# A change to a kernel

A Trainium2 kernel in Tile. Each change is traced through the code before it is run; then its result is given, and at the end why.

## The inputs

From the reference program:

~~~python
kernel_name = 'mk_adaln_ffn_d2_seqx_r4_e2e80c'
~~~

The reference program's inputs, by name, type and shape:

~~~text
x: float32 [32, 64, 1024]
cond_512: float32 [32, 128]
L0_cond_weights: float32 [4, 64, 64, 3]
L0_cond_biases: float32 [4, 64]
L0_cond_mod_w: float32 [4, 64, 128]
L0_cond_mod_b: float32 [4, 64]
L0_ffn_A: float32 [64, 16, 1024]
L0_ffn_B: float32 [64, 1024, 16]
L0_ffn_Wr: float32 [64, 1024]
L1_cond_weights: float32 [4, 64, 64, 3]
L1_cond_biases: float32 [4, 64]
L1_cond_mod_w: float32 [4, 64, 128]
L1_cond_mod_b: float32 [4, 64]
L1_ffn_qweight: int32 [128, 1024]
L1_ffn_scales: float32 [1024, 1]
L1_ffn_zeros: float32 [1024, 1]
L1_ffn_bias: float32 [1024]
~~~

## The kernel

This version passes the check below. Parts that the changes do not touch are left out, as marked.

~~~python
from contextlib import ExitStack, nullcontext
import concourse.bass as bass
import concourse.tile as tile
from concourse import mybir
from concourse.masks import make_identity
from concourse._compat import with_exitstack
F32 = mybir.dt.float32
I32 = mybir.dt.int32
F32R = mybir.dt.float32r
AF = mybir.ActivationFunctionType
ALU = mybir.AluOpType
AX = mybir.AxisListType
P = 128
C = 64
NL = 4
KT = 3
B = 32
NP = B // 2
L = 1024
HL = L // 2
HQ = HL // 2 + 1
NC = L // P
H = 512
E = 64
R = 16
TOPK = 16
PACK = 8
QW = L + 2
QC = QW // 3
SCALING = 2.0
EPS = 1e-8 * C * KT
LOW = -3.0e38
NT = 7
NB = 9
CHUNKS = ((0, 18), (18, 41), (41, 64))
AW = E + E * R
BITS = 12
RADIX = float(1 << BITS)
YD, YO, YE = HQ, 3 * HQ, 4 * HQ + 1
XD, XE, Y, FW = L + 4, 3 * HQ - 1, YE + 4 * P, 8 * P
O_XE = 2 * XD
O_Y = O_XE + 2 * XE
O_FW = O_Y + 2 * Y
CV = O_FW + 2 * FW
@with_exitstack
def adaln_ffn_kernel(ctx: ExitStack, tc: tile.TileContext, t, out: bass.AP):
    nc = tc.nc
    PS = bass.MemoryType.PSUM
    const = ctx.enter_context(tc.tile_pool(name="const", bufs=1))
    dram = ctx.enter_context(tc.tile_pool(name="dram", bufs=1, space=bass.MemoryType.DRAM))
    wk = ctx.enter_context(tc.tile_pool(name="wk", bufs=2))
    wts = ctx.enter_context(tc.tile_pool(name="wts", bufs=1))
    tok = ctx.enter_context(tc.tile_pool(name="tok", bufs=2))
    tiny = ctx.enter_context(tc.tile_pool(name="tiny", bufs=1))
    cps = ctx.enter_context(tc.tile_pool(name="cps", bufs=3, space=PS))
    mps = ctx.enter_context(tc.tile_pool(name="mps", bufs=1, space=PS))
    fps = ctx.enter_context(tc.tile_pool(name="fps", bufs=4, space=PS))
    halves = [slice(0, C), slice(C, P)]
    def cpst(name):
        return cps.tile([P, H], F32, tag="cps", name=name)
    def mpst(name):
        return mps.tile([P, H], F32, tag="mps", name=name)
    def fpst(name):
        return fps.tile([P, H], F32, tag="fps", name=name)
    ident = const.tile([P, P], F32, name="ident")
    make_identity(nc, ident)
    cv = const.tile([P, CV], F32, name="cv")
    cw = const.tile([P, NL, KT, P], F32, name="cw")
    cu = const.tile([P, KT, P], F32, name="cu")
    tw = const.tile([P, 2, 2, C], F32, name="tw")
    iw = const.tile([P, 6, 2, C], F32, name="iw")
    w3p = const.tile([P, 2, C], F32, name="w3p")
    c0 = const.tile([P, 3, P], F32, name="c0")
    sty0 = const.tile([P, B], F32, name="sty0")
    al0 = const.tile([P, B], F32, name="al0")
    be0 = const.tile([P, B], F32, name="be0")
    al1 = const.tile([P, B], F32, name="al1")
    al2 = const.tile([P, B], F32, name="al2")
    alp = const.tile([P, NL, NP], F32, name="alp")
    bep = const.tile([P, NL, NP], F32, name="bep")
    styp = const.tile([P, NP], F32, name="styp")
    rows = const.tile([B, 2, C], F32, name="rows")
    re = const.tile([P, 2, 2, P], F32, name="re")
    xg = const.tile([P, NP, 2, 8], F32, name="xg")
    eps = const.tile([P, 1], F32, name="eps")
    condT = const.tile([P, B], F32, name="condT")
    x1d = dram.tile([NP, P, 4, L // 4], F32, name="x1d")
    x1e = dram.tile([NP, P, 2, XE], F32, name="x1e")
    hgd = dram.tile([NP, P, L], F32, name="hgd")
    rowd = dram.tile([2, B, 2, C], F32, name="rowd")
    red = dram.tile([2, NP, 2, 2, 2, C], F32, name="red")
    def xdv(n):
        return cv[:, (n % 2) * XD : (n % 2 + 1) * XD]
    def xev(n):
        o = O_XE + (n % 2) * XE
        return cv[:, o : o + XE]
    def yv(n):
        o = O_Y + (n % 2) * Y
        return cv[:, o : o + Y]
    def fwv(n):
        o = O_FW + (n % 2) * FW
        return cv[:, o : o + FW]
    def tokens(tag, name, dt=F32R):
        return tok.tile([P, NC, P], dt, tag=tag, name=name, bufs=1 if tag == "td" else 2)
    def block(k, shape, dt, name):
        return wts.tile(shape, dt, tag=f"w{k}", name=name)
    def high(src, name):
        v = wk.tile([P, H], I32, tag="hi", name=name, bufs=2)[:, : src.shape[1]]
        nc.vector.tensor_scalar(
            v, src.bitcast(I32), BITS, BITS, ALU.logical_shift_right, ALU.logical_shift_left
        )
        return v.bitcast(F32)
    done, tbl, outers = {}, {}, {}
    WHOLE = (0, 1)
    def zeros_once():
        nc.vector.memset(eps, EPS)
        nc.gpsimd.memset(cw.rearrange("p b c d -> p (b c d)"), 0.0)
        nc.gpsimd.memset(cu.rearrange("p c d -> p (c d)"), 0.0)
        for v in (tw, iw):
            nc.gpsimd.memset(v.rearrange("p a b c -> p (a b c)"), 0.0)
        nc.gpsimd.memset(w3p[C:, 1], 0.0)
        nc.gpsimd.memset(re.rearrange("p a b c -> p (a b c)"), 0.0)
        nc.gpsimd.memset(c0.rearrange("p c d -> p (c d)"), 0.0)
    def factors(i, *rooms):
        used = [0 for _ in rooms]
        def tmp(*shape):
            n = 1
            for s in shape:
                n *= s
            k = next(k for k, v in enumerate(rooms) if used[k] + n <= v.shape[1])
            v = rooms[k][:, used[k] : used[k] + n]
            used[k] += n
            if len(shape) == 2:
                v = v.rearrange("p (a b) -> p a b", a=shape[0])
            if len(shape) == 3:
                v = v.rearrange("p (a b c) -> p a b c", a=shape[0], b=shape[1])
            return v
# ... lines 138 to 188 left out
                done["blur"] = nc.gpsimd.tensor_copy(
                    iw[hs, o : o + len(k), o], t0[hs, 1 + k[0] : 2 + k[-1] : 2]
                )
# ... lines 192 to 207 left out
        ps = cpst(f"w2t{i}")
# ... lines 209 to 218 left out
        def bib(l):
            return bi[:, l : l + 1].to_broadcast([P, B])
# ... lines 221 to 232 left out
        for h, hs in enumerate(halves):
# ... lines 234 to 239 left out
            )
        yield
        tm, cst = tmp(B), tmp(B)
        for l, src in ((2, be[:, 1]), (3, tm)):
            ps = mpst(f"cs{i}_{l}")[:, :B]
            for k in range(KT):
                nc.tensor.matmul(ps, cw[:, l, k], src, start=(k == 0), stop=(k == KT - 1))
            dst = tm if l == 2 else cst
            nc.vector.scalar_tensor_tensor(dst, ps, 8.0, al[:, l], ALU.mult, ALU.mult)
            nc.vector.tensor_tensor(dst, dst, be[:, l], ALU.add)
            if l == 2:
                yield
        last_rows(i, 1, cst)
        nc.sync.dma_start(rowd[i], rows)
        yield
    def last_rows(i, k, v):
        ps = mpst(f"rows{i}_{k}")
        nc.tensor.transpose(ps[:B, :C], v[:C], ident[:C, :C])
        nc.scalar.copy(rows[:, k], ps[:B, :C])
        if i == 0:
            ps = fpst(f"rows{i}_{k}b")[:, : 4 * C].rearrange("p (n c) -> p n c", n=4)
            for n in range(4):
                nc.tensor.matmul(
                    ps[:, n],
                    ident[:B, n : n + 1].to_broadcast([B, P]),
                    rows[:, k],
                    start=True,
                    stop=True,
                )
            for p in WHOLE:
                if k == 0:
                    tbl[i, p] = wk.tile([P, 2, 2, C], F32, tag="tbl", name=f"tbl{i}_{p}", bufs=3)
                nc.scalar.copy(tbl[i, p][:, :, k], ps[:, 2 * p : 2 * p + 2])
    def split_weights(raw, w, ks, into, name):
        for k in ks:
            ws = block(k, [P, 3, w], F32R, f"{name}{k}")
            for c in range(0, w, H):
                cs = slice(c, min(c + H, w))
                h = high(raw[k][:, cs], f"{name}h{k}_{c}")
                nc.gpsimd.tensor_tensor(ws[:, 1, cs], raw[k][:, cs], h, ALU.subtract)
                nc.scalar.copy(ws[:, 0, cs], h)
            nc.vector.scalar_tensor_tensor(
                ws[:, 2], ws[:, 1], -RADIX, ws[:, 0], ALU.mult, ALU.add
            )
            into.append(ws)
    def load_a():
        raw = []
        wr = t["wrT"].rearrange("(s q) e -> s q e", q=NC)
        av = t["aT"].rearrange("(s q) f -> s q f", q=NC)
        for n, (a, b) in enumerate(((0, 3), (3, 6), (6, 8))):
            r = block(5 + n, [P, 3, AW], F32, f"araw{n}")
            nc.gpsimd.dma_start(r[:, : b - a, :E], wr[:, a:b])
            nc.gpsimd.dma_start(r[:, : b - a, E:], av[:, a:b])
            raw += [r[:, j] for j in range(b - a)]
        return raw
    def load_b(ks, into):
        for k in ks:
            r = cv[:, k * L : (k + 1) * L]
            nc.sync.dma_start(r, t["bm"][k * P : (k + 1) * P])
            into.append(r)
    def load_q():
        qw = wk.tile([P, L], I32, tag="w4", name="qw", bufs=3)
        nc.sync.dma_start(qw, t["qweight"])
        return qw
    def unpacked(qw):
        wq = []
        for j in range(PACK):
            if j % 3 == 0:
                w = block(j // 3, [P, 3, QW], F32R, f"wq{j}")
            v = w[:, j % 3]
            nc.gpsimd.memset(v[:, 0:1].bitcast(F32), 1.0)
            nc.gpsimd.memset(v[:, 1:2].bitcast(F32), 0.0)
            for c in range(2):
                nib = wk.tile([P, H], I32, tag="hi", name=f"nib{j}_{c}", bufs=2)
# ... lines 314 to 327 left out
    def ends(i, lo, hi, room, behind=()):
# ... lines 329 to 332 left out
        def tmp(w):
            v = room[:, used[0] : used[0] + n * w].rearrange("p (n w) -> p n w", w=w)
            used[0] += n * w
            return v
        def scaled(dst, ps, l):
            a = alp[:, l, lo:hi].unsqueeze(2).to_broadcast([P, n, dst.shape[2]])
            b = bep[:, l, lo:hi].unsqueeze(2).to_broadcast([P, n, dst.shape[2]])
            nc.vector.tensor_tensor(dst, ps, a, ALU.mult)
            eng.tensor_tensor(dst, dst, b, ALU.add)
        def sides(v):
            return v.rearrange("p n (s w) -> p n s w", s=2)
        xe = tmp(14)
# ... lines 345 to 347 left out
        behind = iter(behind)
        def next_behind():
            v = next(behind, None)
            return tc.issue_after(v.ins) if v else nullcontext()
# ... lines 352 to 357 left out
        ps = mpst(f"ye{g}")[:, : n * 10].rearrange("p (n w) -> p n w", w=10)
# ... lines 359 to 367 left out
        ps = mpst(f"ue{g}")[:, : n * 18].rearrange("p (n w) -> p n w", w=18)
# ... lines 369 to 380 left out
        yield
        def blur(dst, v, count):
            m = sides(tmp(2 * count))
            eng.tensor_tensor(dst, v[..., 0:count], v[..., 3 : 3 + count], ALU.add)
            eng.tensor_tensor(m, v[..., 1 : 1 + count], v[..., 2 : 2 + count], ALU.add)
            nc.vector.scalar_tensor_tensor(dst, m, 3.0, dst, ALU.mult, ALU.add)
        ze = tmp(16)
        nc.gpsimd.memset(ze[:, :, 0:1], 0.0)
        nc.gpsimd.memset(ze[:, :, 15:16], 0.0)
        blur(sides(ze[:, :, 1:15]), sides(ue), 7)
        ve = tmp(16)
        nc.gpsimd.memset(ve[:, :, 0:2], 0.0)
        nc.gpsimd.memset(ve[:, :, 14:16], 0.0)
        ps = mpst(f"ve{g}")[:, : n * 12].rearrange("p (n w) -> p n w", w=12)
        for k in range(KT):
            nc.tensor.matmul(
                sides(ps), cw[:, 2, k], sides(ze)[..., k : k + 6], start=(k == 0), stop=(k == KT - 1)
            )
        with next_behind():
            scaled(ve[:, :, 2:14], ps, 2)
        bt = sides(tmp(10))
        blur(bt, sides(ve), 5)
        if i == 1:
            yield
        ps = mpst(f"re{g}")[:, : n * 4].rearrange("p (n w) -> p n w", w=4)
        for k in range(KT):
            nc.tensor.matmul(
                sides(ps), cw[:, 3, k], bt[..., k : k + 3 : 2], start=(k == 0), stop=(k == KT - 1)
            )
        rp = tmp(4)
        with next_behind():
            scaled(rp, ps, 3)
        if i == 1:
            yield
        ps = mpst(f"rt{g}")
        nc.tensor.transpose(ps[: 4 * n, :P], rp.rearrange("p n w -> p (n w)"), ident)
        rt = room[: 4 * n, used[0] : used[0] + P]
        done["re"] = nc.scalar.copy(rt, ps[: 4 * n, :P])
        if lo == 0 and i == 0:
            outers[0] = rt
        for w in range(2):
            nc.sync.dma_start(
                red[i, lo:hi, :, :, 1 - w].rearrange("n s h c -> (n s) h c"),
                rt[w : 4 * n : 2].rearrange("q (h c) -> q h c", h=2),
            )
    def tables(i, p):
        v = tbl[i, p] = wk.tile([P, 2, 2, C], F32, tag="tbl", name=f"tbl{i}_{p}", bufs=3)
        nc.sync.dma_start(
            v.rearrange("p a b c -> p (a b c)"),
            rowd[i, 2 * p : 2 * p + 2].rearrange("a b c -> (a b c)").partition_broadcast(P),
        )
    def outer_outputs(i, p):
        v = re[:, p % 2].rearrange("p h c -> p (h c)")
        for s, row in enumerate((slice(0, 1), slice(P - 1, P))):
            nc.sync.dma_start(v[row], red[i, p, s : s + 1].rearrange("s h v c -> s (h v c)"))
    def composed1(i, p):
        r = wk.tile([P, 2, 2, C], F32, tag="r3", name=f"r3_{i}_{p}", bufs=1)
        for h in range(2):
            n = 2 * p + h
            nc.vector.scalar_tensor_tensor(
                r[:, :, h],
                w3p,
                al2[:, n : n + 1],
                tbl[i, p][:, h, 0].unsqueeze(1).to_broadcast([P, 2, C]),
                ALU.mult,
                ALU.mult,
            )
        ps = (fpst if i == 1 and p > 2 else mpst)(f"g{i}_{p}")
        for k in range(2):
            nc.tensor.matmul(
                ps[:, k * P : (k + 2) * P],
                tw[:, k].rearrange("p a b -> p (a b)"),
                r.rearrange("p a b c -> p (a b c)"),
                start=(k == 0),
                stop=(k == 1),
                skip_group_check=True,
            )
        g = wk.tile([P, 3, 2, C], F32, tag="g", name=f"gs{i}_{p}", bufs=1)
        v = ps[:, : 3 * P].rearrange("p (k h c) -> p k h c", k=3, h=2)
        for h in range(2):
            n = 2 * p + h
            nc.scalar.activation(g[:, :, h], v[:, :, h], AF.Copy, scale=al1[:, n : n + 1])
        return g
    def composed2(i, p, g):
        ps = mpst(f"f{i}_{p}")
# ... lines 466 to 468 left out
        for m, (e, n, k) in enumerate(steps):
            v = gv[:, 0::2] if k == 0 else gv[:, 1:2]
            done["f"] = nc.tensor.matmul(
                pv[:, n : n + 2 - k],
                iw[:, e].rearrange("p a b -> p (a b)"),
                v,
                start=(m == 0),
                stop=(m == len(steps) - 1),
                skip_group_check=True,
            )
        pv = ps.rearrange("p (n h c) -> p n h c", n=4, h=2)
        fw = []
        for h in range(2):
            f = fwv(h)
            once = i == 0 and p == 0
            f8 = f[:, : 8 * C].rearrange("p (k c) -> p k c", c=C)
            nc.scalar.copy(f8[:, 0::2], pv[:, :, h])
            copy = nc.vector.tensor_copy if once else nc.scalar.copy
            copy(f8[:C, 1::2], pv[C:, :, h])
            copy(f8[C:, 1:7:2], pv[:C, 1:, h])
            v = f[:, : 4 * P].rearrange("p (a two b) -> p a two b", two=2, b=P)
            (nc.vector if once else nc.gpsimd).tensor_tensor(
                f[:, 4 * P : 6 * P].rearrange("p (a b) -> p a b", b=P),
                v[:, :, 0],
                v[:, :, 1],
                ALU.add,
            )
            done["sum"] = nc.gpsimd.tensor_tensor(
                f[:, 6 * P :], f[:, : 2 * P], f[:, 2 * P : 4 * P], ALU.add
            )
            fw.append(f)
        return fw
    def clear(i):
        for n in range(2):
            if i == 0:
                nc.gpsimd.memset(xdv(n)[:, 0 : L + 3 : L + 2], 0.0)
            nc.gpsimd.memset(fwv(n)[C:, NT * C : 8 * C], 0.0)
    def clear_y(ys):
        for y in ys:
            nc.gpsimd.memset(y[:, YO : YO + HQ + 1 : HQ], 0.0)
    def load_x(i, n):
        if i == 0:
            xd = xdv(n)
            src = t["x"][n // 2, halves[n % 2], :]
            nc.sync.dma_start(xd[:C, 2 : L + 2], src)
            done["x"] = nc.sync.dma_start(xd[C:, 1 : L + 1], src)
            return xd[:, 2 : L + 3 : 4], xd[:, 0 : L + 1 : 4], xd[:, 4 : L + 1 : 4]
        for f in range(2):
            nc.sync.dma_start(xev(n)[halves[f]], x1e[n // 2, halves[n % 2], f, :])
    def differences(n, mid, before, behind):
        xe = xev(n)
        s = sty0[:, n : n + 1]
        nc.scalar.activation(xe[:, :HQ], mid, AF.Copy, scale=s)
        nc.vector.scalar_tensor_tensor(
            xe[:, 2 * HQ - 1 :], before, s, xe[:, :HQ], ALU.mult, ALU.subtract
        )
        done["xe"] = nc.vector.scalar_tensor_tensor(
            xe[:, HQ : 2 * HQ - 1], behind, s, xe[:, : HQ - 1], ALU.mult, ALU.subtract
        )
    def modulated(n):
        nc.scalar.activation(
            xdv(n)[:, : 3 * P], c0.rearrange("p a b -> p (a b)"), AF.Copy, scale=sty0[:, n : n + 1]
        )
    def first(i, n, y):
        a = al0[:, n : n + 1]
        xe = xev(n)
        w = c0 if i == 0 else xdv(n)[:, : 3 * P].rearrange("p (a b) -> p a b", a=3)
        mid = cpst(f"c{i}_{n}_1")[:, :HQ]
        nc.tensor.matmul(mid, w[:, 1], xe[:, :HQ], start=True, stop=True)
        yt = wk.tile([P, HQ], F32, tag="yt", name=f"yt{i}_{n}", bufs=2)
        nc.scalar.activation(yt, mid, AF.Identity, bias=be0[:, n : n + 1], scale=a)
        yb, yo = y[:, :HQ], y[:, YO : YO + HQ + 1]
        for q, w_, d, o in ((0, HQ, yb, 2 * HQ - 1), (2, HQ - 1, yo[:, 1:HQ], HQ)):
            ps = cpst(f"c{i}_{n}_{q}")[:, :w_]
            done["c"] = nc.tensor.matmul(ps, w[:, q], xe[:, o : o + w_], start=True, stop=True)
            nc.vector.scalar_tensor_tensor(d, ps, a, yt[:, :w_], ALU.mult, ALU.add)
        nc.vector.memset(yb[:C, 0:1], 0.0)
        nc.vector.memset(yb[C:, HQ - 1 : HQ], 0.0)
        d = y[:, YD:YO].rearrange("p (a b) -> p a b", a=2)
        for k in range(2):
            nc.vector.tensor_tensor(d[:, k], yo[:, k : k + HQ], yb, ALU.subtract)
        e = y[:, YE:].rearrange("p (a two b) -> p a two b", a=2, two=2)
        for k in range(2):
            nc.gpsimd.tensor_tensor(
                e[:, :, k], d[:, :, 2 * k : 2 * k + HQ - 2 : 2], d[:, :, 1 : HQ - 1 : 2], ALU.subtract
            )
        return y
    def rest(i, n, y, f):
        p, h = n // 2, n % 2
        whole = i == 0 and p in WHOLE
        key = f"x{i}_{p}"
        if h == 0:
            th = tokens("th", f"th{key}", F32 if whole else F32R)
            toks[key] = [th] if whole else [th, tokens("tl", f"tl{key}")]
        hs = halves[h]
        th = toks[key][0][:, :, hs]
        both = wk.tile([P, 4 * HQ], F32, tag="rt", name=f"rt{i}_{n}", bufs=1)
        def w(k):
            return f[:, k * P : (k + 1) * P]
        d = y[:, YD:YO].rearrange("p (a b) -> p a b", a=2)
        ps = cpst(f"r{i}_{n}_0")
        for j in range(2):
            for k in range(2):
                nc.tensor.matmul(
                    ps[:, j * P : (j + 1) * P],
                    y[:, j + k : j + k + 2 * P - 1 : 2],
# ... lines 575 to 578 left out
        for j in range(2):
            nc.tensor.matmul(
                ps[:, (2 + j) * P : (3 + j) * P],
                d[:, j, 1 : HQ - 1 : 2],
                w(6 + j),
                start=True,
                stop=True,
            )
        m = both[:, H : H + 2 * P]
        done["m"] = nc.vector.tensor_tensor(
            m.rearrange("p (q c) -> p q c", c=C),
            ps[:, 2 * P :].rearrange("p (q c) -> p q c", c=C),
            tbl[i, p][:, h, 1].unsqueeze(1).to_broadcast([P, 4, C]),
            ALU.add,
        )
        nc.vector.tensor_tensor(
            both[:, :H].rearrange("p (i q b) -> p i q b", q=2, i=2),
            ps[:, : 2 * P].rearrange("p (i b) -> p i b", i=2).unsqueeze(2).to_broadcast([P, 2, 2, P]),
            m.rearrange("p (q b) -> p q b", q=2).unsqueeze(1).to_broadcast([P, 2, 2, P]),
            ALU.add,
        )
        ps = (fpst if i == 1 and p > 0 else cpst)(f"r{i}_{n}_1")
        for j in range(4):
            q, k = j % 2, j // 2
            done["r"] = nc.tensor.matmul(
                ps[:, j * P : (j + 1) * P],
                y[:, YE + (2 * q + k) * P : YE + (2 * q + k + 1) * P],
                w(q + 2 * k),
                start=True,
                stop=True,
            )
        def shape(v):
            return v.rearrange("p (k c) -> p k c", c=C)
        if whole:
            done["r0"] = nc.vector.tensor_tensor(th, shape(ps), shape(both[:, :H]), ALU.add)
            return
        nc.vector.tensor_tensor(ps, ps, both[:, :H], ALU.add)
        nc.vector.copy_predicated(
            ps.rearrange("p (j c) -> p j c", j=4)[:, 0::3],
            ident[:, 0 : P : P - 1].bitcast(I32).unsqueeze(2).to_broadcast([P, 2, P]),
            re[:, p % 2, h].unsqueeze(1).to_broadcast([P, 2, P]),
        )
        split(ps, shape, th, toks[key][1][:, :, hs], f"h{i}_{p}_{h}")
        if i == 0 and h == 1:
            scaled_low(toks[key][1])
    def outer(p):
        th = toks[f"x0_{p}"][0]
        for s, row in enumerate((0, P - 1)):
            for v in range(2):
                if p in outers:
                    src = outers[p][4 * p + 2 * s + 1 - v :][:1]
                    src = src.rearrange("a (h c) -> a h c", h=2)
                else:
                    src = red[0, p, s : s + 1, :, v]
                nc.sync.dma_start(
                    th[row : row + 1, (NC - 2) * s + v].rearrange("a (h c) -> a h c", h=2), src
                )
    def split(ps, shape, hi, lo, name):
        h = shape(high(ps, name))
        nc.vector.tensor_tensor(lo, shape(ps), h, ALU.subtract)
        nc.scalar.copy(hi, h)
    def scaled_low(v):
        v = v.rearrange("p a b -> p (a b)")
        nc.scalar.activation(v, v, AF.Copy, scale=RADIX)
    toks = {}
    def crossed(key):
        if key in toks and len(toks[key]) == 2:
            td = tokens("td", f"td{key}")
            done["td"] = nc.gpsimd.tensor_tensor(
                *(v.rearrange("p a b -> p (a b)") for v in (td, *toks[key])), ALU.subtract
            )
            toks[key].append(td)
    def at(k):
        return k ^ 1
    def product(chunk, key, ws, order, limbs, ks=range(NC), first=0, last=NC - 1):
        banks, cols = chunk
        n = len(toks[key])
        for l in limbs:
            if l < n:
                for k in ks:
                    w = ws[k]
                    if n > 1:
                        w = w[:, l]
                    nc.tensor.matmul(
                        banks[l == 2],
                        toks[key][l][:, order(k)],
                        w[:, cols],
                        start=(k == first and l != 1),
                        stop=(k == last and l in (2, min(n, 2) - 1)),
                    )
    Q, D = (0, 1), (2,)
    def layer0(p, ws):
        hs = wk.tile([P, AW], F32, tag="w4", name=f"hs{p}", bufs=3)
        key = f"x0_{p}"
        whole = p in WHOLE
        def joined(col, w, qd):
            dst = hs[:, col : col + w]
            if whole:
                nc.scalar.copy(dst, qd[0])
                return
            nc.scalar.activation(dst, qd[0], AF.Copy, scale=1.0 + 1.0 / RADIX)
            nc.vector.scalar_tensor_tensor(dst, qd[1], -1.0 / RADIX, dst, ALU.mult, ALU.add)
        ga = tiny.tile([P, E], F32, tag="ga", name=f"ga_{p}")
        def gates():
            s0 = hs[:, :E]
            m0 = tiny.tile([P, 8], F32, tag="m0", name=f"m0_{p}")
            m1 = tiny.tile([P, 8], F32, tag="m1", name=f"m1_{p}")
            s1 = tiny.tile([P, E], F32, tag="s1", name=f"s1_{p}")
            s2 = tiny.tile([P, E], F32, tag="s2", name=f"s2_{p}")
# ... lines 688 to 691 left out
            nm = tiny.tile([P, 1], F32, tag="nm", name=f"nm_{p}")
            nc.vector.tensor_scalar_mul(nm, m0[:, 0:1], -1.0)
            ex = tiny.tile([P, E], F32, tag="ex", name=f"ex_{p}")
            nc.scalar.activation(ex, s0, AF.Exp, bias=nm)
            su = tiny.tile([P, 1], F32, tag="su", name=f"su_{p}")
# ... lines 697 to 700 left out
        def gated(c):
            a, b = CHUNKS[c]
            v = hs[:, E + a * R : E + b * R].rearrange("p (e r) -> p e r", r=R)
            g = ga[:, a:b].unsqueeze(2).to_broadcast([P, b - a, R])
            nc.gpsimd.tensor_tensor(v, v, g, ALU.mult)
        def chunk(c):
            a, b = CHUNKS[c]
            w = (b - a) * R + (E if c == 0 else 0)
            col = a * R + (E if c > 0 else 0)
            banks = [fpst(f"h{p}_{c}_{j}")[:, :w] for j in range(1 if whole else 2)]
            return banks, slice(col, col + w)
        def done_with(c, ch):
            product(ch, key, ws, at, D)
            joined(ch[1].start, ch[1].stop - ch[1].start, ch[0])
        if whole:
            three = [chunk(c) for c in range(3)]
            ks = (2, 3, 4, 5, 0, 1, 6, 7) if p == 0 else tuple(range(NC))
            for n, k in enumerate(ks):
                for ch in three:
                    product(ch, key, ws, at, Q, (k,), ks[0], ks[-1])
                if n in (1, 2, 4, 5, 6):
                    yield
            for c, ch in enumerate(three):
                done_with(c, ch)
                if c == 0:
                    gates()
            yield
            for c in range(3):
                gated(c)
            nc.sync.dma_start(hgd[p], hs[:, E:])
            return
        two = []
        for c in range(2):
            two.append(chunk(c))
            product(two[c], key, ws, at, Q)
            yield
        for c in range(2):
            done_with(c, two[c])
# ... lines 739 to 749 left out
    def load_h(p):
        hg = wk.tile([P, L], F32, tag="w4", name=f"hg{p}", bufs=3)
        nc.sync.dma_start(hg, hgd[p])
        return hg
    def turned_h(p, hg):
        whole = p in WHOLE
        key = f"h{p}"
        th = tokens("th", f"th{key}", F32 if whole else F32R)
# ... lines 758 to 766 left out
            def d(v):
                return v[:, ks].rearrange("p a b -> p (a b)")
# ... lines 769 to 775 left out
    def load_residual(p):
        if p in WHOLE:
            v = tokens("tl", f"xres{p}", F32).rearrange("p a b -> p (a b)")
        elif p < NP - 1:
            v = cv[:, O_Y + Y : O_Y + Y + L]
        elif p < NP:
            v = wk.tile([P, L], F32, tag="w4", name="xres", bufs=3)
        else:
            return
        nc.sync.dma_start(v, t["x"][p])
        residual[p] = v
    def layer0b(p, ws):
        whole = p in WHOLE
        key = f"h{p}"
        xres = residual.pop(p)
        x1 = wk.tile([P, L], F32, tag="w4", name=f"x1_{p}", bufs=3)
        x4 = x1.rearrange("p (f j) -> p j f", f=4)
        def banks(c):
            return [fpst(f"o{p}_{c}_{j}") for j in range(1 if whole else 2)]
        def joined(c, qd):
            cs = slice(c * H, (c + 1) * H)
            v = xres[:, cs]
            if not whole:
                nc.vector.scalar_tensor_tensor(v, qd[1], -SCALING / RADIX, v, ALU.mult, ALU.add)
            nc.vector.scalar_tensor_tensor(
                x4[:, c * P : (c + 1) * P],
                qd[0].rearrange("p (j f) -> p j f", f=4),
                SCALING if whole else SCALING * (1.0 + 1.0 / RADIX),
                v.rearrange("p (j f) -> p j f", f=4),
                ALU.mult,
                ALU.add,
            )
# ... lines 808 to 829 left out
        dd = wk.tile([P, 4 * HQ], F32, tag="rt", name=f"dd{p}", bufs=1)
# ... lines 831 to 842 left out
    def load_x1(p):
        if p < NP:
            v = wk.tile([P, L], F32, tag="w4", name=f"xb_{p}", bufs=3)
            nc.sync.dma_start(v, x1d[p].rearrange("p f j -> p (f j)"))
            residual[NP + p] = v
    def with_bias(p, aux):
        if p < NP:
            o = residual[p] = wk.tile([P, L], F32, tag="w4", name=f"o1_{p}", bufs=3)
            nc.gpsimd.tensor_tensor(
                o.rearrange("p (j f) -> p j f", f=4),
                residual.pop(NP + p).rearrange("p (f j) -> p j f", f=4),
                aux[:, 2].rearrange("p (j f) -> p j f", f=4),
                ALU.add,
            )
    def layer1(p, wq, aux):
        o = residual.pop(p)
        for c in range(3):
# ... lines 860 to 862 left out
            for j, half in enumerate(toks[f"x1_{p}"]):
# ... lines 864 to 871 left out
                if j == 0:
                    yield
            if c == 2:
                with_bias(p + 1, aux)
            a = 2 if c == 0 else 0
            cs = slice(c * QC + a - 2, (c + 1) * QC - 2)
            if c == 0:
                nrs = tiny.tile([P, 1], F32, tag="nrs", name=f"nrs{p}")
                nc.vector.tensor_scalar_mul(nrs, ps[:, 0:1], -1.0)
                nc.vector.scalar_tensor_tensor(o, aux[:, 1], nrs, o, ALU.mult, ALU.add)
            s = wk.tile([P, QC], F32, tag="yt", name=f"sc{p}_{c}", bufs=2)[:, : QC - a]
            nc.vector.tensor_tensor(s, ps[:, a:], aux[:, 0, cs], ALU.mult)
            nc.gpsimd.tensor_tensor(o[:, cs], o[:, cs], s, ALU.add)
            yield
        nc.sync.dma_start(out[p], o)
    todo = [(i, p) for i in range(2) for p in range(NP)]
    LAST = NP - 4
    xin, ys, gs, fw = {}, {}, {}, {}
    def load(k, h=None):
        if k < len(todo):
            i, p = todo[k]
            for h in range(2) if h is None else (h,):
                xin.setdefault(k, []).append(load_x(i, 2 * p + h))
    def tables_of(k):
        if k < len(todo):
            tables(*todo[k])
    def outer_of(k):
        if k < len(todo):
            outer_outputs(*todo[k])
    def begin(k):
        if k < len(todo):
            i, p = todo[k]
            for h in range(2):
                if i == 0:
                    differences(2 * p + h, *xin[k][h])
                else:
                    modulated(2 * p + h)
    def compose(k):
        if k < len(todo):
            gs[k] = composed1(*todo[k])
    def conv(k, h, y=None):
        if k < len(todo):
            i, n = todo[k][0], 2 * todo[k][1] + h
            y = yv(n) if y is None else y
            ys.setdefault(k, []).append(first(i, n, y))
            if i == 1:
                load(k + 1, h)
    def weights(k):
        if k < len(todo):
            fw[k] = composed2(*todo[k], gs.pop(k))
    def later(k, h):
        if k < len(todo):
            i, p = todo[k]
            rest(i, 2 * p + h, ys[k][h], fw[k][h])
    def run(g):
        for _ in g:
            pass
    nc.sync.dma_start(condT, t["condT"])
    zeros_once()
    set0 = factors(0, *(block(k, [P, 3 * AW], F32, f"room{k}") for k in range(2)))
    next(set0)
    clear(0)
    room4 = block(4, [P, 3 * AW], F32, "room4")
    y1 = [room4[:, h * Y : (h + 1) * Y] for h in range(2)]
    clear_y([yv(0), yv(1)] + y1)
    load(0)
    with tc.issue_after(done["x"].ins):
        for s, c in enumerate((0, L - 8)):
            nc.sync.dma_start(xg[:, :, s], t["x"][:, :, c : c + 8].rearrange("n p w -> p n w"))
    for _ in range(2):
        next(set0)
    with tc.issue_after(done["blur"].ins):
        begin(0)
        compose(0)
        for h in range(2):
            conv(0, h)
    anchors = [done["xe"]]
    load(1)
    weights(0)
    with tc.issue_after(done["f"].ins):
        next(set0)
    with tc.issue_after(done["sum"].ins):
        araw = load_a()
    with tc.issue_after(done["f"].ins):
        begin(1)
        compose(1)
        for h in range(2):
            conv(1, h, y1[h])
    with tc.issue_after(done["c"].ins):
        run(set0)
    set_ends = ends(0, 0, NP, block(2, [P, 3 * AW], F32, "room2"), anchors)
    for h in range(2):
        next(set_ends)
        later(0, h)
        anchors.append(done["r0"])
    run(set_ends)
    outer(0)
    load(2)
    tables_of(2)
    behind = [done[v].ins for v in ("re", "r0")]
    with ExitStack() as stack:
        for v in behind:
            stack.enter_context(tc.issue_after(v))
        weights(1)
    wa, wb, braw = [], [], []
    for k in range(NP):
        last = k == NP - 1
        ahead = k == len(WHOLE)
        if k + 2 < NP and not ahead:
            begin(k + 2)
        if k + 2 < NP:
            outer_of(k + 2)
        if ahead:
            load(k + 3)
            tables_of(k + 3)
            for h in range(2):
                later(k + 1, h)
                conv(k + 2, h)
            weights(k + 2)
        if last:
            hg = load_h(0)
        main = layer0(k, araw if k in WHOLE else wa)
        next(main)
        if k == 0:
            with ExitStack() as stack:
                for v in behind:
                    stack.enter_context(tc.issue_after(v))
                split_weights(araw, AW, range(5), wa, "wa")
        if k + 3 < NP and not ahead:
            load(k + 3)
            tables_of(k + 3)
        beside = [[] for _ in range(5)]
        if not ahead and not last:
            beside[1] += [(later, k + 1, 0)]
            beside[3] += [(later, k + 1, 1)]
            if k + 2 < NP:
                beside[2] += [(conv, k + 2, 0), (compose, k + 2)]
                beside[4] += [(conv, k + 2, 1)]
        if k == 1:
            kept = wk.tile([P, AW], F32, tag="w4", name="kept", bufs=3)
            nc.scalar.copy(kept, araw[7])
            araw[7] = kept
            beside[1] += [(split_weights, araw, AW, (5,), wa, "wa")]
            beside[3] += [(split_weights, araw, AW, (6,), wa, "wa")]
            beside[4] += [(weights, k + 2)]
        for fs in beside:
            for f, *v in fs:
                f(*v)
            next(main)
        if last:
            load_b(range(5, NC), braw)
            turned_h(0, hg)
        elif k + 1 in WHOLE:
            outer(k + 1)
        if k + 2 < NP and not ahead and k != 1:
            weights(k + 2)
        if k == 1:
            begin(k + 3)
# ... lines 1030 to 1144 left out
def kernel(**inputs):
# ... lines 1146 to 1150 left out
    for name, a in _laid_out({k: _np.asarray(v) for k, v in inputs.items()}).items():
        arrays[f"in_{name}_dram"] = a
        args[name] = nc.dram_tensor(
            f"in_{name}_dram", a.shape, mybir.dt.from_np(a.dtype), kind="ExternalInput"
        ).ap()
    out = nc.dram_tensor("out_dram", (NP, P, L), F32, kind="ExternalOutput").ap()
# ... lines 1157 to 1161 left out
~~~

## The check

Each version is built for the chip and then run in the instruction-level simulator with its race detector on. The run must end, and the outputs must be finite and agree with the reference within bounds. A version can fail by a data race, a semaphore race, a deadlock, NaN or inf, wrong values, a read of memory that it has not written, or a refusal by the build. The simulator fills memory that was never written with NaN and refuses most reads of bytes that still belong to an earlier tile. Tile gives a tile its slot at its first write; tiles of one tag take their slots in the order in which the code first writes them, while other ready work may be reordered; a deadlock over slots is found when the kernel is built.

## Change 1, to the kernel above

~~~diff
--- before.py
+++ after.py
@@ -112,6 +112,7 @@
         return v.bitcast(F32)
     done, tbl, outers = {}, {}, {}
     WHOLE = (0, 1)
+    DIRECT = 4
     def zeros_once():
         nc.vector.memset(eps, EPS)
         nc.gpsimd.memset(cw.rearrange("p b c d -> p (b c d)"), 0.0)
@@ -257,19 +258,21 @@
         nc.tensor.transpose(ps[:B, :C], v[:C], ident[:C, :C])
         nc.scalar.copy(rows[:, k], ps[:B, :C])
         if i == 0:
-            ps = fpst(f"rows{i}_{k}b")[:, : 4 * C].rearrange("p (n c) -> p n c", n=4)
-            for n in range(4):
-                nc.tensor.matmul(
-                    ps[:, n],
-                    ident[:B, n : n + 1].to_broadcast([B, P]),
-                    rows[:, k],
-                    start=True,
-                    stop=True,
-                )
-            for p in WHOLE:
-                if k == 0:
-                    tbl[i, p] = wk.tile([P, 2, 2, C], F32, tag="tbl", name=f"tbl{i}_{p}", bufs=3)
-                nc.scalar.copy(tbl[i, p][:, :, k], ps[:, 2 * p : 2 * p + 2])
+            spread_rows(0, k)
+    def spread_rows(p, k):
+        ps = fpst(f"rows{k}_{p}")[:, :P].rearrange("p (n c) -> p n c", n=2)
+        for h in range(2):
+            n = 2 * p + h
+            nc.tensor.matmul(
+                ps[:, h],
+                ident[:B, n : n + 1].to_broadcast([B, P]),
+                rows[:, k],
+                start=True,
+                stop=True,
+            )
+        if k == 0:
+            tbl[0, p] = wk.tile([P, 2, 2, C], F32, tag="tbl", name=f"tbl0_{p}", bufs=3)
+        nc.scalar.copy(tbl[0, p][:, :, k], ps)
     def split_weights(raw, w, ks, into, name):
         for k in ks:
             ws = block(k, [P, 3, w], F32R, f"{name}{k}")
@@ -281,16 +284,20 @@
             nc.vector.scalar_tensor_tensor(
                 ws[:, 2], ws[:, 1], -RADIX, ws[:, 0], ALU.mult, ALU.add
             )
-            into.append(ws)
+            into[k] = ws
     def load_a():
-        raw = []
         wr = t["wrT"].rearrange("(s q) e -> s q e", q=NC)
         av = t["aT"].rearrange("(s q) f -> s q f", q=NC)
-        for n, (a, b) in enumerate(((0, 3), (3, 6), (6, 8))):
+        raw = [None] * NC
+        for n, parts in enumerate((((2, 5),), ((5, 6), (0, 2)), ((6, 8),))):
             r = block(5 + n, [P, 3, AW], F32, f"araw{n}")
-            nc.gpsimd.dma_start(r[:, : b - a, :E], wr[:, a:b])
-            nc.gpsimd.dma_start(r[:, : b - a, E:], av[:, a:b])
-            raw += [r[:, j] for j in range(b - a)]
+            j = 0
+            for a, b in parts:
+                nc.sync.dma_start(r[:, j : j + b - a, E:], av[:, a:b])
+                nc.sync.dma_start(r[:, j : j + b - a, :E], wr[:, a:b])
+                for q in range(a, b):
+                    raw[q] = r[:, j + q - a]
+                j += b - a
         return raw
     def load_b(ks, into):
         for k in ks:
@@ -400,8 +407,7 @@
             scaled(ve[:, :, 2:14], ps, 2)
         bt = sides(tmp(10))
         blur(bt, sides(ve), 5)
-        if i == 1:
-            yield
+        yield
         ps = mpst(f"re{g}")[:, : n * 4].rearrange("p (n w) -> p n w", w=4)
         for k in range(KT):
             nc.tensor.matmul(
@@ -410,8 +416,7 @@
         rp = tmp(4)
         with next_behind():
             scaled(rp, ps, 3)
-        if i == 1:
-            yield
+        yield
         ps = mpst(f"rt{g}")
         nc.tensor.transpose(ps[: 4 * n, :P], rp.rearrange("p n w -> p (n w)"), ident)
         rt = room[: 4 * n, used[0] : used[0] + P]
@@ -486,8 +491,11 @@
             copy = nc.vector.tensor_copy if once else nc.scalar.copy
             copy(f8[:C, 1::2], pv[C:, :, h])
             copy(f8[C:, 1:7:2], pv[:C, 1:, h])
+            fw.append(f)
+            if i == 0 and p in WHOLE:
+                continue
             v = f[:, : 4 * P].rearrange("p (a two b) -> p a two b", two=2, b=P)
-            (nc.vector if once else nc.gpsimd).tensor_tensor(
+            nc.gpsimd.tensor_tensor(
                 f[:, 4 * P : 6 * P].rearrange("p (a b) -> p a b", b=P),
                 v[:, :, 0],
                 v[:, :, 1],
@@ -496,7 +504,6 @@
             done["sum"] = nc.gpsimd.tensor_tensor(
                 f[:, 6 * P :], f[:, : 2 * P], f[:, 2 * P : 4 * P], ALU.add
             )
-            fw.append(f)
         return fw
     def clear(i):
         for n in range(2):
@@ -506,9 +513,9 @@
     def clear_y(ys):
         for y in ys:
             nc.gpsimd.memset(y[:, YO : YO + HQ + 1 : HQ], 0.0)
-    def load_x(i, n):
+    def load_x(i, n, room=None):
         if i == 0:
-            xd = xdv(n)
+            xd = xdv(n) if room is None else room
             src = t["x"][n // 2, halves[n % 2], :]
             nc.sync.dma_start(xd[:C, 2 : L + 2], src)
             done["x"] = nc.sync.dma_start(xd[C:, 1 : L + 1], src)
@@ -529,21 +536,8 @@
         nc.scalar.activation(
             xdv(n)[:, : 3 * P], c0.rearrange("p a b -> p (a b)"), AF.Copy, scale=sty0[:, n : n + 1]
         )
-    def first(i, n, y):
-        a = al0[:, n : n + 1]
-        xe = xev(n)
-        w = c0 if i == 0 else xdv(n)[:, : 3 * P].rearrange("p (a b) -> p a b", a=3)
-        mid = cpst(f"c{i}_{n}_1")[:, :HQ]
-        nc.tensor.matmul(mid, w[:, 1], xe[:, :HQ], start=True, stop=True)
-        yt = wk.tile([P, HQ], F32, tag="yt", name=f"yt{i}_{n}", bufs=2)
-        nc.scalar.activation(yt, mid, AF.Identity, bias=be0[:, n : n + 1], scale=a)
+    def differences_of(y):
         yb, yo = y[:, :HQ], y[:, YO : YO + HQ + 1]
-        for q, w_, d, o in ((0, HQ, yb, 2 * HQ - 1), (2, HQ - 1, yo[:, 1:HQ], HQ)):
-            ps = cpst(f"c{i}_{n}_{q}")[:, :w_]
-            done["c"] = nc.tensor.matmul(ps, w[:, q], xe[:, o : o + w_], start=True, stop=True)
-            nc.vector.scalar_tensor_tensor(d, ps, a, yt[:, :w_], ALU.mult, ALU.add)
-        nc.vector.memset(yb[:C, 0:1], 0.0)
-        nc.vector.memset(yb[C:, HQ - 1 : HQ], 0.0)
         d = y[:, YD:YO].rearrange("p (a b) -> p a b", a=2)
         for k in range(2):
             nc.vector.tensor_tensor(d[:, k], yo[:, k : k + HQ], yb, ALU.subtract)
@@ -552,6 +546,41 @@
             nc.gpsimd.tensor_tensor(
                 e[:, :, k], d[:, :, 2 * k : 2 * k + HQ - 2 : 2], d[:, :, 1 : HQ - 1 : 2], ALU.subtract
             )
+    def first(i, n, y, x):
+        a = al0[:, n : n + 1]
+        p = n // 2
+        if i == 0 and p in WHOLE:
+            yb, yo = (y[:, o : o + w] for o, w in zip(((0, YO), (YD, YE))[p], (HQ, HQ + 1)))
+        else:
+            yb, yo = y[:, :HQ], y[:, YO : YO + HQ + 1]
+        if i == 0 and p < DIRECT:
+            w = wk.tile([P, 3, P], F32, tag="cm", name=f"cm{n}", bufs=2)
+            nc.scalar.activation(w, c0, AF.Copy, scale=sty0[:, n : n + 1])
+            mid, before, behind = x
+            for q, d, v in ((0, yb, before), (2, yo[:, 1:HQ], behind)):
+                ps = cpst(f"c{i}_{n}_{q}")[:, : d.shape[1]]
+                nc.tensor.matmul(ps, w[:, 2 - q], mid[:, : d.shape[1]], start=True, stop=False)
+                done["c"] = nc.tensor.matmul(ps, w[:, q], v, start=False, stop=True)
+                nc.scalar.activation(d, ps, AF.Identity, bias=be0[:, n : n + 1], scale=a)
+            nc.vector.memset(yb[:C, 0:1], 0.0)
+            nc.vector.memset(yb[C:, HQ - 1 : HQ], 0.0)
+            if p in WHOLE:
+                return yb, yo
+            differences_of(y)
+            return y
+        xe = xev(n)
+        w = c0 if i == 0 else xdv(n)[:, : 3 * P].rearrange("p (a b) -> p a b", a=3)
+        mid = cpst(f"c{i}_{n}_1")[:, :HQ]
+        nc.tensor.matmul(mid, w[:, 1], xe[:, :HQ], start=True, stop=True)
+        yt = wk.tile([P, HQ], F32, tag="yt", name=f"yt{i}_{n}", bufs=2)
+        nc.scalar.activation(yt, mid, AF.Identity, bias=be0[:, n : n + 1], scale=a)
+        for q, w_, d, o in ((0, HQ, yb, 2 * HQ - 1), (2, HQ - 1, yo[:, 1:HQ], HQ)):
+            ps = cpst(f"c{i}_{n}_{q}")[:, :w_]
+            done["c"] = nc.tensor.matmul(ps, w[:, q], xe[:, o : o + w_], start=True, stop=True)
+            nc.vector.scalar_tensor_tensor(d, ps, a, yt[:, :w_], ALU.mult, ALU.add)
+        nc.vector.memset(yb[:C, 0:1], 0.0)
+        nc.vector.memset(yb[C:, HQ - 1 : HQ], 0.0)
+        differences_of(y)
         return y
     def rest(i, n, y, f):
         p, h = n // 2, n % 2
@@ -562,9 +591,28 @@
             toks[key] = [th] if whole else [th, tokens("tl", f"tl{key}")]
         hs = halves[h]
         th = toks[key][0][:, :, hs]
-        both = wk.tile([P, 4 * HQ], F32, tag="rt", name=f"rt{i}_{n}", bufs=1)
         def w(k):
             return f[:, k * P : (k + 1) * P]
+        def shape(v):
+            return v.rearrange("p (k c) -> p k c", c=C)
+        if whole:
+            yb, yo = y
+            ps = cpst(f"r{i}_{n}")
+            for j in range(4):
+                for k in range(4):
+                    v = (yo, yb)[(j + k) % 2]
+                    o = j // 2 + k // 2 + (j % 2) * (k % 2)
+                    done["r"] = nc.tensor.matmul(
+                        ps[:, j * P : (j + 1) * P],
+                        v[:, o : o + 2 * P - 1 : 2],
+                        w(k),
+                        start=(k == 0),
+                        stop=(k == 3),
+                    )
+            c = tbl[i, p][:, h, 1].unsqueeze(1).to_broadcast([P, 2 * 4, C])
+            done["r0"] = nc.vector.tensor_tensor(th, shape(ps), c, ALU.add)
+            return
+        both = wk.tile([P, 4 * HQ], F32, tag="rt", name=f"rt{i}_{n}", bufs=1)
         d = y[:, YD:YO].rearrange("p (a b) -> p a b", a=2)
         ps = cpst(f"r{i}_{n}_0")
         for j in range(2):
@@ -607,11 +655,6 @@
                 start=True,
                 stop=True,
             )
-        def shape(v):
-            return v.rearrange("p (k c) -> p k c", c=C)
-        if whole:
-            done["r0"] = nc.vector.tensor_tensor(th, shape(ps), shape(both[:, :H]), ALU.add)
-            return
         nc.vector.tensor_tensor(ps, ps, both[:, :H], ALU.add)
         nc.vector.copy_predicated(
             ps.rearrange("p (j c) -> p j c", j=4)[:, 0::3],
@@ -714,11 +757,11 @@
             joined(ch[1].start, ch[1].stop - ch[1].start, ch[0])
         if whole:
             three = [chunk(c) for c in range(3)]
-            ks = (2, 3, 4, 5, 0, 1, 6, 7) if p == 0 else tuple(range(NC))
+            ks = (2, 3, 4, 5, 0, 1, 6, 7)
             for n, k in enumerate(ks):
                 for ch in three:
                     product(ch, key, ws, at, Q, (k,), ks[0], ks[-1])
-                if n in (1, 2, 4, 5, 6):
+                if n in (0, 1, 2, 3, 5):
                     yield
             for c, ch in enumerate(three):
                 done_with(c, ch)
@@ -887,11 +930,11 @@
     todo = [(i, p) for i in range(2) for p in range(NP)]
     LAST = NP - 4
     xin, ys, gs, fw = {}, {}, {}, {}
-    def load(k, h=None):
+    def load(k, h=None, rooms=(None, None)):
         if k < len(todo):
             i, p = todo[k]
             for h in range(2) if h is None else (h,):
-                xin.setdefault(k, []).append(load_x(i, 2 * p + h))
+                xin.setdefault(k, []).append(load_x(i, 2 * p + h, rooms[h]))
     def tables_of(k):
         if k < len(todo):
             tables(*todo[k])
@@ -899,7 +942,7 @@
         if k < len(todo):
             outer_outputs(*todo[k])
     def begin(k):
-        if k < len(todo):
+        if DIRECT <= k < len(todo):
             i, p = todo[k]
             for h in range(2):
                 if i == 0:
@@ -909,11 +952,10 @@
     def compose(k):
         if k < len(todo):
             gs[k] = composed1(*todo[k])
-    def conv(k, h, y=None):
+    def conv(k, h):
         if k < len(todo):
             i, n = todo[k][0], 2 * todo[k][1] + h
-            y = yv(n) if y is None else y
-            ys.setdefault(k, []).append(first(i, n, y))
+            ys.setdefault(k, []).append(first(i, n, yv(n), xin[k][h]))
             if i == 1:
                 load(k + 1, h)
     def weights(k):
@@ -932,48 +974,38 @@
     next(set0)
     clear(0)
     room4 = block(4, [P, 3 * AW], F32, "room4")
-    y1 = [room4[:, h * Y : (h + 1) * Y] for h in range(2)]
-    clear_y([yv(0), yv(1)] + y1)
+    x1 = [room4[:, h * XD : (h + 1) * XD] for h in range(2)]
+    for v in x1:
+        nc.gpsimd.memset(v[:, 0 : L + 3 : L + 2], 0.0)
+    clear_y([yv(0), yv(1)])
+    for h in range(2):
+        nc.gpsimd.memset(yv(h)[:, YE : YE + HQ + 1 : HQ], 0.0)
     load(0)
-    with tc.issue_after(done["x"].ins):
-        for s, c in enumerate((0, L - 8)):
-            nc.sync.dma_start(xg[:, :, s], t["x"][:, :, c : c + 8].rearrange("n p w -> p n w"))
+    load(1, rooms=x1)
+    araw = load_a()
+    for s, c in enumerate((0, L - 8)):
+        nc.sync.dma_start(xg[:, :, s], t["x"][:, :, c : c + 8].rearrange("n p w -> p n w"))
     for _ in range(2):
         next(set0)
-    with tc.issue_after(done["blur"].ins):
-        begin(0)
-        compose(0)
-        for h in range(2):
-            conv(0, h)
-    anchors = [done["xe"]]
-    load(1)
+    compose(0)
+    for h in range(2):
+        conv(0, h)
     weights(0)
-    with tc.issue_after(done["f"].ins):
-        next(set0)
-    with tc.issue_after(done["sum"].ins):
-        araw = load_a()
-    with tc.issue_after(done["f"].ins):
-        begin(1)
-        compose(1)
-        for h in range(2):
-            conv(1, h, y1[h])
-    with tc.issue_after(done["c"].ins):
-        run(set0)
-    set_ends = ends(0, 0, NP, block(2, [P, 3 * AW], F32, "room2"), anchors)
+    run(set0)
+    spread_rows(1, 0)
     for h in range(2):
-        next(set_ends)
+        conv(1, h)
+    compose(1)
+    for h in range(2):
         later(0, h)
-        anchors.append(done["r0"])
-    run(set_ends)
-    outer(0)
+    spread_rows(1, 1)
+    weights(1)
     load(2)
     tables_of(2)
-    behind = [done[v].ins for v in ("re", "r0")]
-    with ExitStack() as stack:
-        for v in behind:
-            stack.enter_context(tc.issue_after(v))
-        weights(1)
-    wa, wb, braw = [], [], []
+    set_ends = ends(0, 0, NP, block(2, [P, 3 * AW], F32, "room2"))
+    next(set_ends)
+    next(set_ends)
+    wa, wb, braw = {}, {}, []
     for k in range(NP):
         last = k == NP - 1
         ahead = k == len(WHOLE)
@@ -993,14 +1025,15 @@
         main = layer0(k, araw if k in WHOLE else wa)
         next(main)
         if k == 0:
-            with ExitStack() as stack:
-                for v in behind:
-                    stack.enter_context(tc.issue_after(v))
-                split_weights(araw, AW, range(5), wa, "wa")
+            split_weights(araw, AW, (3, 0, 1, 2, 4), wa, "wa")
         if k + 3 < NP and not ahead:
             load(k + 3)
             tables_of(k + 3)
         beside = [[] for _ in range(5)]
+        if k == 0:
+            beside[0] += [(next, set_ends)]
+            beside[2] += [(next, set_ends)]
+            beside[3] += [(run, set_ends), (outer, 0)]
         if not ahead and not last:
             beside[1] += [(later, k + 1, 0)]
             beside[3] += [(later, k + 1, 1)]
~~~

### Trace

1. Hunks in order.
 - `DIRECT = 4` is a new constant.
 - `last_rows` now calls `spread_rows(p, k)`: one `fps` bank and one `tbl` tile per pair.
 - `split_weights` and `load_a` index by k. Block 5 holds araw 2,3,4; block 6 holds 5,0,1; block 7 holds 6,7. Their DMAs move to sync.
 - `ends` yields for i == 0 too.
 - `composed2` skips the filter sums for whole pairs.
 - `load_x` takes a room.
 - `first` gains a direct path with new tag `cm`, bufs=2, [P,3,P]. `rest` gains a 16-matmul path for whole pairs.
 - `layer0` uses one ks order, with yields after n in (0,1,2,3,5).
 - `begin` starts at `DIRECT`, and `conv` passes `xin[k][h]`.
 - The prologue is reordered, and `set_ends` is finished inside k = 0.

2. `spread_rows`: is `rows` written before it is broadcast? `nc.scalar.copy(rows[:, k], ...)` precedes `spread_rows(0, k)`. `spread_rows(1, 0)` comes after `run(set0)`, so both row sets exist. It creates `tbl[0, 1]`, which `compose(1)` reads afterwards. `spread_rows(1, 1)` precedes the first `later(1, ...)`. The `tbl` tiles are first written in the order 0, 1, 2, which fits bufs=3. Nothing is read unwritten here.

3. araw placement. Block 5 has parts (2,5), giving j = 0..2. Block 6 has (5,6) at j = 0, then (0,2) at j = 1,2. Block 7 has (6,8) at j = 0,1. Every raw[q] is set, and the wr and av slices agree with it.

4. Can slots lock? At k = 0 `split_weights(araw, AW, (3, 0, 1, 2, 4), ...)` creates wa2 on tag w2 while `ends` still uses room2. wa2's first write needs room2 released, which needs the rest of `ends` and `outer(0)`. Those use `mps`, room2 and DMAs, and no `hi` tile or wa tile. They are ready work that may pass the waiting split. The two `hi` tiles held by wa2 stall only the rest of wa2's own split, wa4 and later splits. No cycle follows.

5. At k = 1 wa5 is created after n = 1, while n = 2 (k = 4) still reads block 5. wa6 is created after n = 3, while n = 4,5 (k = 0,1) still read block 6. Those matmuls need tokens, araw and banks that are already held, none of which comes from wa5 or wa6. The slots free once the PE passes them and the splits that read blocks 5 and 6 are done, so this is a delay.

6. `outer(0)` against the product. It writes token blocks 0,1,6,7. With `at(k) = k ^ 1` the order 2,3,4,5 reads tokens 3,2,5,4. The next steps of `main` run n = 1, 2, 3 after beside[0], [1], [2]. Then beside[3] runs `ends` and `outer(0)`, and only then does n = 4 read token 1. For p = 1, `outer(1)` is called at the end of k = 0. Both orders hold.

7. Direct convolution for whole pairs. The old form gives c1·mid + c0·(before − mid). The new form is c2·mid + c0·before, equal if c1 = c0 + c2; the lines filling c0 are left out. Widths: mid and before have 257 elements and behind 256; `mid[:, : d.shape[1]]` matches 257 or 256. Each `cm` is written in full before its matmuls. The edges of yo are zeroed at YO and YO+257 for p = 0, and at YE and YE+257 for p = 1. For p = 1, yb spans 257..513 and yo 1029..1286 within Y = 1541, so pair 0's ranges 0..256 and 771..1028 are untouched. The views are disjoint.

8. `rest`, whole. The largest o is 1 + 1 + 1·1 = 3 at j = 3, k = 3, so v = yo covers indices 3..257 with step 2 over `2*P-1` positions. 3 + 255 = 258 is the exclusive end, and yo has 258 columns. For yb, j = 3, k = 2 gives o = 2 and an exclusive end of 257, its full width. Groups j run one after another over disjoint columns of one bank, each closed before the next begins. The Trainium skill's page "PSUM — Partial Sum Buffer" says a first matmul clears bits and leaves data, so finished columns stay.

9. Space, in bytes per partition.
 - const: 54172, of which cv is 34904.
 - wts: 8·13056 = 104448.
 - wk before: w4 13056, hi 4096, tbl 3072, r3 1024, g 1536, yt 2736, rt 4112, total 29632.
 - tok: 20480. Printed tiny tiles: 1100.
 - The sum is 209832. cm adds 2·1536 = 3072, giving 212904.
 The limit is about 208 KiB = 212992 ("SBUF — State Buffer" in the Trainium skill gives it as approximate). Raw, 88 bytes remain. With each tile rounded up to 32 bytes, about 152 more are needed, 64 over. The limit is only approximate, and tiles in left-out lines are unknown, so this remains a real risk without being settled.

10. Who holds the x data when the direct path reads it for pairs 2 and 3? `xdv(n)` selects by `n % 2`, so the two regions are the two halves of one pair and every pair reuses them. Only pair 1 has its own room, `load(1, rooms=x1)`. The prologue calls `load(2)` into xdv(0) and xdv(1).

11. Trip k = 0. `begin(k + 2)` is `begin(2)`. Formerly it ran `differences` at once and moved pair 2 into xe. Now `if DIRECT <= k < len(todo)` is 4 <= 2, false, so nothing reads the x views. Then `if k + 3 < NP and not ahead: load(k + 3)` runs with k = 0, ahead false: `load(3)` writes n = 6,7, again xdv(0) and xdv(1). Only then does beside[2] run `(conv, k + 2, 0)`, and beside[4] the other half. These call `first(0, 4, yv(4), xin[2][0])`, whose views point at xdv(0).

12. Does anything keep pair 2's bytes? `cv` is one const tile, so no second slot is made. Tile orders accesses to the same bytes by the code: load 2, load 3, then conv 2. The matmul therefore correctly waits for load 3 and reads pair 3's x. There is no race and no unwritten read; the values are finite but belong to another pair.

13. Trip k = 1. `begin(3)` is skipped, `load(4)` overwrites both regions, and beside[2] and [4] run `conv(3, h)` on pair 4's x. Then `begin(4)` takes differences of pair 4, which is correct. At k = 2, `ahead` is true: `load(5)` precedes `conv(4, h)`, but conv(4) uses xe, already formed. So exactly pairs 2 and 3 are wrong. Their tokens reach layer 0 and the stored x1, hence out[2] and out[3].

14. Weighing. The overwritten x of pairs 2 and 3 is certain on every schedule and far above rounding. The space total lies within tens of bytes of an approximate limit; a refusal there would come first, but the printed figures do not establish it. The expected outcome is a build that runs to its end and disagrees with the reference.

Verdict before the run: it gives wrong values (chance of passing: 3 in 100).

### Result

The version was refused by the build.

~~~text
ValueError: Not enough space for pool "tiny" with 1.15625 kb per partition, max_allocated=0 in MemoryType.SB. There was 0.9375 kb per partition left
  Pool allocated at kernel.py:54
  line 1191, in kernel: adaln_ffn_kernel(tc, args, out)
~~~

## Trying a fix

Step 9 names the space fault. Pool "tiny" wants 1.15625 kb, 1184 bytes, and 0.9375 kb, 960 bytes, are left: 224 too few. The new tag "cm" set it off with 2·1536 = 3072 bytes. On tag "yt", whose slots hold 1368 bytes (QC = 342), two such tiles add only 336 and stay double-buffered. Two faults lie behind it. Steps 10 to 13 give the x of pairs 2 and 3, so load(3) and load(4) must follow each half's direct convolution. Unnoticed there, trip k = 0 calls outer_of(2), which reads red[0, 2], while the DMAs of ends that write red now come only with run(set_ends) in beside[3]. That read of unwritten DRAM has to follow the run.

~~~diff
--- before.py
+++ after.py
@@ -555,5 +555,5 @@
             yb, yo = y[:, :HQ], y[:, YO : YO + HQ + 1]
         if i == 0 and p < DIRECT:
-            w = wk.tile([P, 3, P], F32, tag="cm", name=f"cm{n}", bufs=2)
+            w = wk.tile([P, 3, P], F32, tag="yt", name=f"cm{n}", bufs=2)
             nc.scalar.activation(w, c0, AF.Copy, scale=sty0[:, n : n + 1])
             mid, before, behind = x
@@ -1012,5 +1012,5 @@
         if k + 2 < NP and not ahead:
             begin(k + 2)
-        if k + 2 < NP:
+        if 0 < k < NP - 2:
             outer_of(k + 2)
         if ahead:
@@ -1028,5 +1028,6 @@
             split_weights(araw, AW, (3, 0, 1, 2, 4), wa, "wa")
         if k + 3 < NP and not ahead:
-            load(k + 3)
+            if k + 2 >= DIRECT:
+                load(k + 3)
             tables_of(k + 3)
         beside = [[] for _ in range(5)]
@@ -1034,5 +1035,5 @@
             beside[0] += [(next, set_ends)]
             beside[2] += [(next, set_ends)]
-            beside[3] += [(run, set_ends), (outer, 0)]
+            beside[3] += [(run, set_ends), (outer, 0), (outer_of, 2)]
         if not ahead and not last:
             beside[1] += [(later, k + 1, 0)]
@@ -1041,4 +1042,7 @@
                 beside[2] += [(conv, k + 2, 0), (compose, k + 2)]
                 beside[4] += [(conv, k + 2, 1)]
+                if k + 2 < DIRECT:
+                    beside[2] += [(load, k + 3, 0)]
+                    beside[4] += [(load, k + 3, 1)]
         if k == 1:
             kept = wk.tile([P, AW], F32, tag="w4", name="kept", bufs=3)
~~~

Dropping "cm" frees 3072 bytes and growing "yt" takes 336, so 960 + 2736 = 3696 remain for the 1184 of "tiny". Each half of x is reloaded only after its direct matmuls, and load(4) still precedes begin(4). red is written before outer_outputs reads it, and later(2, 0) comes a trip afterwards. The risks left are the slot order around wa2 and room2, and the equality c1 = c0 + c2, which rests on left-out lines. Chance of passing: 77 in 100.

The patched version passed the check.

The try's sums left out the padding to 32 bytes: a slot of `yt` took 1376 bytes, so the tag grows by 2·160 = 320 bytes, not 336, and 960 + 3072 - 320 = 3712 bytes remain, not 3696. The run confirms that the pools fit and that all hunks together give right values; the patched version was not run on a chip. The patch cures the fault and keeps the direct path for pairs 0 to 3. It gives up the separate slots for `cm`, which now share two with `yt`, and each half of `load(3)` and `load(4)` waits for its convolution. No run tested the hunks for `load` and `outer_of` alone.

## Why change 1 failed

A pool must fit in what the other pools leave, and a tag costs its largest tile times `bufs`; that rule comes from the allocator's refusal and from the slots that tiles of one tag share. Before the change no `cm` tag existed.

The two faults behind it share another rule: Tile orders accesses to the same bytes as the code writes them, so a read gets what the last write above it left. `begin(2)` and `begin(3)` used to move x into `xe` before the next load, and `run(set_ends)` stood ahead of the loop, so `red` was written before trip 0.

On a chip. The build refuses this version, so no program exists and nothing reaches a chip.

The trace in hindsight. Step 9 reached the cause and step 14 threw it away. Its sums recount correctly: 212904 raw, 152 of padding, 213056 in all against 212992, "64 over". Step 14 then said "the printed figures do not establish it". Left-out tiles could only add to the total, and the printed tiles already put it over the cited figure. The message's 960 bytes put the budget, less whatever was not counted, 160 bytes lower still.

Steps 10 to 13 name a second fault, which step 14 took for the outcome. The patched version lacks it: `(load, k + 3, 0)` and `(load, k + 3, 1)` follow the convolutions of their halves in `beside[2]` and `beside[4]`. The wrong values themselves were not run.

No step visited `outer_of(k + 2)` at k = 0, although step 4 looked at the moved `ends` for slots. The patched version puts that read of `red[0, 2]` behind `(run, set_ends)`. Step 12's "no unwritten read" and "the values are finite" therefore hold for the x data alone: `re` would have taken its rows for pair 2 from `red` before anything wrote them. This fault too was not run by itself.

To carry over. When a change adds a pool tag to a nearly full SBUF, or grows a tag's largest tile or its `bufs`, sum over all printed tags without `offset=` of the SBUF pools open at the same time the largest tile, padded to 32 bytes, times `bufs`. If that lower bound already exceeds the budget, forecast a refusal by the build, and check which slabs of the new tile are ever read. Here the direct path reads only `w[:, 0]` and `w[:, 2]`; the slab `w[:, 1]` took 2·512 = 1024 bytes of `cm`, more than the 224 that were missing.
